# A change to a kernel

A Trainium2 kernel in Tile for eight cores. Each change is traced through the code before it is run; then its result is given, and at the end why.

## The inputs

From the reference program:

~~~python
kernel_name = 'mk_adaln_d1_jaxref_r8_75536b'
~~~

The reference program's inputs, by name, type and shape, before any split over the cores:

~~~text
L0_attn_hidden_states: bfloat16 [8, 256, 256]
L0_attn_wq: bfloat16 [256, 2048]
L0_attn_wk: bfloat16 [256, 512]
L0_attn_wv: bfloat16 [256, 512]
L0_attn_wo: bfloat16 [2048, 256]
L0_attn_query_scale: bfloat16 [128]
L0_attn_key_scale: bfloat16 [128]
L0_ffn_Wg: bfloat16 [8, 256, 256]
L0_ffn_Wu: bfloat16 [8, 256, 256]
L0_ffn_Wd: bfloat16 [8, 256, 256]
L0_ffn_Ga: bfloat16 [2, 256, 64]
L0_ffn_Gb: bfloat16 [2, 64, 256]
L0_ffn_Ua: bfloat16 [2, 256, 64]
L0_ffn_Ub: bfloat16 [2, 64, 256]
L0_ffn_Da: bfloat16 [2, 256, 64]
L0_ffn_Db: bfloat16 [2, 64, 256]
L0_ffn_Wr: bfloat16 [256, 8]
L0_ffn_temperature: bfloat16 [1]
L0_c: bfloat16 [8, 256]
L0_wmod: bfloat16 [256, 1536]
~~~

## The kernel

This version passes the check below.

~~~python
import math
import ml_dtypes
import numpy as np
import concourse.bass as bass
from concourse import mybir
from concourse.libnrt import PhysicalAddress, get_dma_mask_from_physical, logical_to_physical_core_id
BF = mybir.dt.bfloat16
FH = mybir.dt.float16
F32 = mybir.dt.float32
U32 = mybir.dt.uint32
A = mybir.AluOpType
AF = mybir.ActivationFunctionType
AX = mybir.AxisListType
ORDER = """
bn0 silu0 ba0 expw csh bn1 ba1 csl rsa csb_ mp.a rsb mr.a m1.a idb x32_ xh1 xh0 qkg_ pT1 pT0 hT1 hT0 A.k xl_ A.q01 raw.k cnt_ sq.k A.q00 m2.k m1.k
raw.q01 pwv_ ad.k px_ sqa.q01 m1.q01 wvT_ A.q11 m2.q01 ad.q01 M.0 raw.q11 pow.q01 red.k sqa.q11 m1.q11 pow.k eps.q01 rn.q01 m2.q11 ad.q11 raw.q00
pow.q11 eps.k rn.k hb1 sq.q00 A.q10 m2.q00 qn.k eps.q11 Me.0 rn.q11 mp.b m1.q00 raw.q10 M.1 mr.b m1.b red.q00 sqa.q10 qn.q01 m2.q10 C.k m1.q10 Av
pow.q00 ad.q10 Me.1 T.k ad.q00 C.q01 ev T.q01 pow.q10 rp.ga wrf_ S.03 eps.q00 re.ga rn.q00 pw.1 rs.ga th.03 qn.q00 pw.0 eps.q10 rn.q10 rt.ga w16.1
S.02 ru.ga ex.03 rp.gb base.1 th.02 pm.03 ex.02 qn.q10 w16.0 pm.02 re.gb C.q00 rs.gb mk.02 T.q00 C.q10 mk.03 rt.gb pv1.02 T.q10 base.0 S.00 rc1.02
ru.gb pv0.02 th.00 S.11 rc0.02 hb2 dv1.02 ex.00 S.01 dv0.02 pv1.03 qn.q11 th.01 pv0.03 rc1.03 dv1.03 U.1 rc0.03 ex.01 dv0.03 pa.02 pm.00 C.q11 aT.02
pm.01 U.0 mk.00 th.11 T.q11 mk.01 pv0.00 ex.11 pv1.00 rc0.00 dv0.00 S.12 pm.11 wo.02 th.12 rc1.00 pa.03 mk.11 dv1.00 S.13 aT.03 pv1.01 ex.12 S.10
rc1.01 dv1.01 pv0.01 th.10 pm.12 wo.03 rc0.01 pa.00 th.13 mk.12 dv0.01 pv0.12 aT.00 ex.13 rc0.12 wo.00 dv0.12 pv1.12 ex.10 pm.13 pa.01 rc1.12 mk.13
aT.01 dv1.12 silu_warm pm.10 pv1.13 wo.01 mk.10 rc1.13 dv1.13 pa.12 x1a.0 aT.12 pv0.10 x1b.0 wo.12 rc0.10 dv0.10 pv1.10 bn.0 pv0.13 rc1.10 dv1.10
rc0.13 pa.10 dv0.13 aT.10 ba.0 pa.13 rs.0 wo.10 aT.13 pv0.11 xn.0 tp.0 rc0.11 dv0.11 wo.13 h2f.0 pv1.11 h2.0 pl.0 rc1.11 tl.0 dv1.11 gu2.0 u.0 inh.0
z1.0 z2.0 ua.0 pa.11 ub.0 si2.0 rup.0 gu3.0 fb.0 f2.0 aT.11 mu2.0 wo.11 fz.0 si3.0 w0.0 ws.0 gu1.0 no.0 x1a.1 x1b.1 bn.1 la.0 si1.0 ba.1 mu3.0 rs.1
l1.0 mx.0 gu0.0 ix.0 ixf.0 xn.1 fs.0 fd.0 fm.0 ma.0 mb.0 mc.0 w1.0 tp.1 fr.0 si0.0 wt.0 mu1.0 pb1.0 h2f.1 wb1.0 mu0.0 pl.1 h2.1 pb0.0 tl.1 we3.0 gu1.1
u.1 wb0.0 ua.1 ub.1 inh.1 z1.1 we0.0 gu2.1 z2.1 si1.1 rup.1 fb.1 fz.1 mx.1 mu1.1 la.1 si2.1 ld.0 fs.1 ix.1 ixf.1 gu3.1 dl.0 ma.1 mb.1 l1.1 mu2.1 f2.1
gu0.1 w0.1 si3.1 ws.1 no.1 fd.1 fm.1 fr.1 mu3.1 dn0.0 mc.1 si0.1 w1.1 wt.1 db.0 we1.0 pb1.1 mu0.1 pb0.1 wb1.1 dn3.0 we2.0 wb0.1 we3.1 dn1.0 we2.1
dn2.0 we0.1 we1.1 ld.1 y1.0 dn0.1 dl.1 y2.0 dn1.1 send.0 db.1 dn3.1 dn2.1 y1.1 y2.1 send.1
"""
def input_shard_spec():
    return {
        "L0_attn_hidden_states": (("core_a", "core_b", "hbm"), None, None),
        "L0_c": (("core_a", "core_b", "hbm"), None),
    }
def _tables():
    S, D, W = 256, 128, 128
    half = D // 2
    inv = 1.0 / 10000.0 ** (np.arange(half, dtype=np.float32) / half)
    ang = np.outer(np.arange(S, dtype=np.float32), inv)
    cos = np.concatenate([np.cos(ang), np.cos(ang)], -1)
    sin = np.concatenate([np.sin(ang), -np.sin(ang)], -1)
    tok = lambda t: t.reshape(2, 128, D).transpose(1, 0, 2).reshape(128, 2 * D)
    pos = np.arange(S)
    win = (np.abs(pos[:, None] - pos[None, :]) <= W).astype(np.float32)
    cnt = win.sum(-1)
    winp = win.reshape(2, 128, S).transpose(1, 0, 2).reshape(128, 2 * S)
    h = np.concatenate([tok(cos), tok(sin), np.eye(128, dtype=np.float32), winp], 1).astype(np.float16)
    f = np.concatenate(
        [
            np.broadcast_to(1.0 / cnt, (128, S)),
            (1.0 / cnt).reshape(2, 128).T,
            cnt.reshape(2, 128).T,
            np.broadcast_to(np.arange(8), (128, 8)),
            np.eye(128),
        ],
        1,
    ).astype(np.float32)
    return h, f
def kernel(tc, ins, outs):
    nc = tc.nc
    v, s, g_, pe, sp = nc.vector, nc.scalar, nc.gpsimd, nc.tensor, nc.sync
    out = outs[0]
    tab_h, tab_f = _tables()
    d_h = nc.inline_tensor(tab_h, name="tab_h")
    d_f = nc.inline_tensor(tab_f, name="tab_f")
    i = {k[3:]: a for k, a in ins.items()}
    import contextlib
    es = contextlib.ExitStack()
    with es:
        wp = es.enter_context(tc.sbuf_pool(name="w", bufs=1))
        cp = es.enter_context(tc.sbuf_pool(name="c", bufs=1))
        rp = es.enter_context(tc.sbuf_pool(name="r", bufs=2))
        ps = es.enter_context(tc.psum_pool(name="ps", bufs=1))
        def big(name):
            return ps.tile([128, 1024], F32, name=name, tag="big", bufs=2)
        def mid(name, dt=F32):
            return ps.tile([128, 512 if dt == F32 else 1024], dt, name=name, tag="mid", bufs=2)
        warm = wp.tile([128, 1], F32, name="warm")
        v.memset(warm[:], 0.0)
        c_sb = wp.tile([128, 2], BF, name="c_sb")
        wk = wp.tile([128, 2, 512], BF, name="wk")
        tf = wp.tile([128, 396], F32, name="tf")
        qks = wp.tile([128, 2], BF, name="qks")
        x_sb = wp.tile([128, 2, 256], BF, name="x_sb")
        wmod_v = i["wmod"].rearrange("(p k) n -> p k n", k=2)
        wmod = wp.tile([128, 2, 1536], BF, name="wmod")
        th = wp.tile([128, 1152], FH, name="th")
        with tc.manual_schedule():
            s.dma_start(out=c_sb[:], in_=i["c"][0].rearrange("(p k) -> p k", k=2))
            s.dma_start(out=wk[:], in_=i["attn_wk"].rearrange("(k p) n -> p k n", p=128))
            s.activation(warm[:], warm[:], AF.Silu)
            sp.dma_start(out=x_sb[:], in_=i["attn_hidden_states"][0].rearrange("(t p) e -> p t e", p=128))
            sp.dma_start(out=wmod[:, :, 0:512], in_=wmod_v[:, :, 0:512])
            sp.dma_start(out=th[:, 0:640], in_=d_h[:, 0:640])
            sp.dma_start(out=qks[:, 0:1], in_=i["attn_query_scale"].rearrange("(p o) -> p o", o=1))
            sp.dma_start(out=qks[:, 1:2], in_=i["attn_key_scale"].rearrange("(p o) -> p o", o=1))
        wq = wp.tile([128, 2, 2048], BF, name="wq")
        wq_v = i["attn_wq"].rearrange("(k p) n -> p k n", p=128)
        wv = wp.tile([128, 2, 512], BF, name="wv")
        sp.dma_start(out=wq[:, :, 0:1024], in_=wq_v[:, :, 0:1024])
        sp.dma_start(out=wv[:], in_=i["attn_wv"].rearrange("(k p) n -> p k n", p=128))
        sp.dma_start(out=th[:, 640:1152], in_=d_h[:, 640:1152])
        sp.dma_start(out=tf[:], in_=d_f[:, :])
        sp.dma_start(out=wq[:, :, 1024:2048], in_=wq_v[:, :, 1024:2048])
        wo = wp.tile([128, 16, 256], BF, name="wo")
        sp.dma_start(out=wo[:], in_=i["attn_wo"].rearrange("(h p) n -> p h n", p=128))
        sp.dma_start(out=wmod[:, :, 512:1536], in_=wmod_v[:, :, 512:1536])
        wr = wp.tile([128, 2, 8], BF, name="wr")
        sp.dma_start(out=wr[:], in_=i["ffn_Wr"].rearrange("(k p) e -> p k e", p=128))
        temp = wp.tile([128, 1], BF, name="temp")
        sp.dma_start(out=temp[:], in_=i["ffn_temperature"].rearrange("(o p) -> o p", o=1).to_broadcast([128, 1]))
        wg = wp.tile([128, 8, 2, 256], BF, name="wg")
        wu = wp.tile([128, 8, 2, 256], BF, name="wu")
        wd = wp.tile([128, 8, 2, 256], BF, name="wd")
        gu_a = wp.tile([128, 2, 2, 128], BF, name="gu_a")
        gu_b = wp.tile([128, 2, 256], BF, name="gu_b")
        d_a = wp.tile([128, 2, 2, 64], BF, name="d_a")
        d_b = wp.tile([128, 256], BF, name="d_b")
        ev = lambda n: i[n].rearrange("e (k p) f -> p e k f", p=128)
        for lo, hi in ((0, 4), (4, 8)):
            for w_t, nm in ((wg, "ffn_Wg"), (wu, "ffn_Wu"), (wd, "ffn_Wd")):
                sp.dma_start(out=w_t[:, lo:hi], in_=ev(nm)[:, lo:hi])
        for e in range(2):
            sp.dma_start(out=gu_a[:, e, :, 0:64], in_=ev("ffn_Ga")[:, e])
            sp.dma_start(out=gu_a[:, e, :, 64:128], in_=ev("ffn_Ua")[:, e])
        sp.dma_start(out=gu_b[0:64], in_=i["ffn_Gb"].rearrange("e r f -> r e f"))
        sp.dma_start(out=gu_b[64:128], in_=i["ffn_Ub"].rearrange("e r f -> r e f"))
        for e in range(2):
            sp.dma_start(out=d_a[:, e], in_=ev("ffn_Da")[:, e])
        sp.dma_start(out=d_b[:], in_=i["ffn_Db"].rearrange("e r d -> (e r) d"))
        cos_t = th[:, 0:256].rearrange("p (t d) -> p t d", t=2)
        sin_t = th[:, 256:512].rearrange("p (t d) -> p t d", t=2)
        idh = th[:, 512:640]
        win = th[:, 640:1152].rearrange("p (k q) -> p k q", k=2)
        r0_row = tf[:, 0:256]
        r0_col = tf[:, 256:258]
        cnt_col = tf[:, 258:260]
        iota8 = tf[:, 260:268]
        idf = tf[:, 268:396]
        idb = wp.tile([128, 128], BF, name="idb")
        half_c = wp.tile([128, 8], F32, name="half_c")
        v.memset(half_c[:], 0.5)
        nhalf_c = wp.tile([128, 2], F32, name="nhalf_c")
        v.memset(nhalf_c[:], -0.5)
        u_bias = wp.tile([128, 1], F32, name="u_bias")
        v.memset(u_bias[:], (0.5 - 1.0 / math.e) / 0.6)
        T = {}
        def task(f):
            T[f.__name__] = f
            return f
        def reg(name, f):
            T[name] = f
        cs = cp.tile([128, 2], F32, name="cs")
        cs_hl = cp.tile([128, 2, 2], BF, name="cs_hl")
        reg("silu0", lambda: s.activation(cs[:], c_sb[:], AF.Silu))
        reg("expw", lambda: s.activation(warm[:], warm[:], AF.Exp))
        reg("csh", lambda: v.tensor_copy(cs_hl[:, :, 0], cs[:]))
        reg("csl", lambda: v.tensor_tensor(cs_hl[:, :, 1], cs[:], cs_hl[:, :, 0], op=A.subtract))
        reg("idb", lambda: v.tensor_copy(idb[:], idh))
        def mod_cols(cols, name):
            n = len(cols)
            pm = mid("pm_" + name)
            for j, c0 in enumerate(cols):
                for k in range(2):
                    pe.matmul(pm[:, 2 * j : 2 * j + 2], wmod[:, k, c0 : c0 + 128], cs_hl[:, k, :], start=(k == 0), stop=(k == 1), skip_group_check=True)
            return pm
        def mod_cols2(pm, m):
            n = m.shape[1]
            v.tensor_reduce(m[:], pm[:, 0 : 2 * n].rearrange("p (n h) -> p n h", h=2), axis=AX.X, op=A.add)
        mA = cp.tile([128, 4], F32, name="mA")
        mB = cp.tile([128, 4], F32, name="mB")
        pm_ = {}
        def mod_tasks(n, m, cols):
            def p():
                pm_[n] = mod_cols(cols, n)
            reg("mp." + n, p)
            reg("mr." + n, lambda: mod_cols2(pm_[n], m))
            reg("m1." + n, lambda: v.tensor_scalar(m[:, 2:4], m[:, 2:4], 1.0, None, op0=A.add))
        mod_tasks("a", mA, [0, 128, 256, 384])
        mod_tasks("b", mB, [768, 896, 1024, 1152])
        mv1 = cp.tile([128, 2, 2], F32, name="mv1")
        st1 = cp.tile([128, 2, 6], F32, name="st1")
        rs1 = cp.tile([128, 2], F32, name="rs1")
        xh = cp.tile([128, 2, 256], FH, name="xh")
        hT = cp.tile([128, 2, 256], FH, name="hT")
        pT_ = {}
        for t in range(2):
            reg("bn%d" % t, lambda t=t: v.bn_stats(st1[:, t], x_sb[:, t]))
            reg("ba%d" % t, lambda t=t: v.bn_aggr(mv1[:, t], st1[:, t]))
            reg("xh%d" % t, lambda t=t: v.tensor_scalar(xh[:, t], x_sb[:, t], mv1[:, t, 0:1], rs1[:, t : t + 1], op0=A.subtract, op1=A.mult))
        reg("rsa", lambda: g_.tensor_scalar(rs1[:], mv1[:, :, 1], 1e-5, None, op0=A.add))
        reg("rsb", lambda: g_.tensor_tensor(rs1[:], rs1[:], nhalf_c[:, 0:2], op=A.pow))
        def pT(k):
            pT_[k] = mid("pTx", FH)
            for t in range(2):
                pe.transpose(pT_[k][:, t * 128 : t * 128 + 128], xh[:, t, k * 128 : k * 128 + 128], idh)
        reg("pT0", lambda: pT(0))
        reg("pT1", lambda: pT(1))
        reg("hT0", lambda: s.activation(hT[:, 0], pT_[0][:, 0:256], AF.Identity, bias=mA[:, 0:1], scale=mA[:, 2:3]))
        reg("hT1", lambda: v.tensor_scalar(hT[:, 1], pT_[1][:, 0:256], mA[:, 3:4], mA[:, 1:2], op0=A.mult, op1=A.add))
        x32 = cp.tile([128, 2, 256], F32, name="x32")
        xl = cp.tile([128, 2, 256], FH, name="xl")
        @task
        def x32_():
            for t in range(2):
                g_.tensor_scalar(x32[:, t], x_sb[:, t], mv1[:, t, 0:1], rs1[:, t : t + 1], op0=A.subtract, op1=A.mult)
        @task
        def xl_():
            g_.tensor_tensor(xl[:], x32[:], xh[:], op=A.subtract)
        qk_g = cp.tile([128, 1], F32, name="qk_g")
        cs_b = cp.tile([128, 4, 128], BF, name="cs_b")
        @task
        def qkg_():
            v.tensor_tensor(qk_g[:], qks[:, 0:1], qks[:, 1:2], op=A.mult)
        @task
        def csb_():
            v.tensor_copy(cs_b[:], cs_hl[:].rearrange("p k h -> p (k h)")[:, :, None].to_broadcast([128, 4, 128]))
        b_, raw_, sq_, m1_, m2_, ss_, nr_, rn_, qn_, pq_, T_ = ({} for _ in range(11))
        def chunk(c):
            cos8 = cos_t[:, :, None, :].to_broadcast([128, 2, 4, 128]) if c == "k" else cos_t[:, int(c[1])][:, None, :].to_broadcast([128, 8, 128])
            sin8 = sin_t[:, :, None, :].to_broadcast([128, 2, 4, 128]) if c == "k" else sin_t[:, int(c[1])][:, None, :].to_broadcast([128, 8, 128])
            shp = (lambda a: a[:].rearrange("p (t h) d -> p t h d", t=2)) if c == "k" else (lambda a: a[:])
            def A_():
                b = big("b_" + c)
                for n in range(2):
                    t = n if c == "k" else int(c[1])
                    w_ap = wk if c == "k" else wq[:, :, (2 * int(c[2]) + n) * 512 : (2 * int(c[2]) + n) * 512 + 512]
                    for k in range(2):
                        pe.matmul(b[:, n * 512 : n * 512 + 512], hT[:, k, t * 128 : t * 128 + 128], w_ap[:, k], start=(k == 0), stop=(k == 1))
                b_[c] = b
            def raw():
                raw_[c] = rp.tile([128, 8, 128], FH, name="raw", bufs=3)
                s.activation(raw_[c][:].rearrange("p h d -> p (h d)"), b_[c][:], AF.Copy)
            def sq():
                sq_[c] = rp.tile([128, 8, 128], F32, name="sq", bufs=3)
                s.activation(sq_[c][:], raw_[c][:], AF.Square)
            def sqa():
                j_ = rp.tile([128, 8, 128], BF, name="sqj", bufs=2)
                ss_[c] = rp.tile([128, 8], F32, name="ss", bufs=3)
                for h in range(8):
                    s.activation(j_[:, h], raw_[c][:, h], AF.Square, accum_out=ss_[c][:, h : h + 1])
            def m1():
                m1_[c] = rp.tile([128, 8, 128], FH, name="m1", bufs=3)
                v.tensor_tensor(shp(m1_[c]), shp(raw_[c]), cos8, op=A.mult)
            def m2():
                m2_[c] = rp.tile([128, 8, 128], FH, name="m2", bufs=3)
                v.tensor_tensor(shp(m2_[c]), shp(raw_[c]), sin8, op=A.mult)
            def ad():
                f1, f2 = m1_[c], m2_[c]
                v.tensor_tensor(f1[:, :, 0:64], f1[:, :, 0:64], f2[:, :, 64:128], op=A.add)
                v.tensor_tensor(f1[:, :, 64:128], f1[:, :, 64:128], f2[:, :, 0:64], op=A.add)
            def red():
                ss_[c] = rp.tile([128, 8], F32, name="ss", bufs=3)
                v.tensor_reduce(ss_[c][:], sq_[c][:], axis=AX.X, op=A.add)
            def pow_():
                nr_[c] = rp.tile([128, 8], F32, name="nr", bufs=3)
                g_.tensor_tensor(nr_[c][:], ss_[c][:], half_c[:], op=A.pow)
            def eps():
                v.tensor_scalar(nr_[c][:], nr_[c][:], 1e-6, None, op0=A.add)
            def rn():
                rn_[c] = rp.tile([128, 8], F32, name="rn", bufs=3)
                v.reciprocal(rn_[c][:], nr_[c][:])
            def qn():
                qn_[c] = rp.tile([128, 8, 128], FH, name="qn", bufs=3)
                g_.tensor_tensor(qn_[c][:], m1_[c][:], rn_[c][:][:, :, None].to_broadcast([128, 8, 128]), op=A.mult)
            def qnv():
                qn_[c] = rp.tile([128, 8, 128], FH, name="qn", bufs=3)
                for h in range(8):
                    v.tensor_scalar(qn_[c][:, h], m1_[c][:, h], rn_[c][:, h : h + 1], None, op0=A.mult)
            def C_():
                pq_[c] = mid("pq_" + c, FH)
                for h in range(8):
                    pe.transpose(pq_[c][:, h * 128 : h * 128 + 128], qn_[c][:, h, :], idh)
            def T__():
                T_[c] = cp.tile([128, 8, 128], FH, name="T_" + c)
                of = T_[c][:].rearrange("p h q -> p (h q)")
                if c == "k":
                    s.activation(of, pq_[c][:], AF.Copy, scale=qk_g[:])
                else:
                    v.tensor_copy(of, pq_[c][:])
            def Ta():
                T_[c] = cp.tile([128, 8, 128], FH, name="T_" + c)
                s.activation(T_[c][:].rearrange("p h q -> p (h q)"), pq_[c][:], AF.Copy)
            for nm, f in (("A", A_), ("raw", raw), ("sq", sq), ("sqa", sqa), ("m1", m1), ("m2", m2), ("ad", ad), ("red", red), ("pow", pow_), ("eps", eps), ("rn", rn), ("qn", qn), ("qnv", qnv), ("C", C_), ("T", T__), ("Ta", Ta)):
                reg(nm + "." + c, f)
        for c in ("k", "q00", "q01", "q10", "q11"):
            chunk(c)
        v1 = cp.tile([128, 2, 4, 130], FH, name="v1")
        w16 = cp.tile([128, 2, 4, 130], FH, name="w16")
        base = cp.tile([128, 2, 4, 128], F32, name="base")
        pw_ = {}
        @task
        def cnt_():
            g_.memset(v1[:, :, :, 128:129], 1.0)
            for t in range(2):
                g_.tensor_copy(w16[:, t, :, 128:129], cnt_col[:, t : t + 1][:, :, None].to_broadcast([128, 4, 1]))
        @task
        def Av():
            b = big("b_v")
            for t in range(2):
                for k in range(2):
                    pe.matmul(b[:, t * 512 : t * 512 + 512], hT[:, k, t * 128 : t * 128 + 128], wv[:, k], start=(k == 0), stop=(k == 1))
            b_["v"] = b
        @task
        def ev():
            s.activation(v1[:, :, :, 0:128], b_["v"][:].rearrange("p (t h d) -> p t h d", t=2, h=4), AF.Copy)
        def win_sum(t):
            def pw():
                pw_[t] = mid("pw%d" % t)
                for k in range(2):
                    pe.matmul(pw_[t][:], win[:, k, t * 128 : t * 128 + 128], v1[:, k, :, 0:128], start=(k == 0), stop=(k == 1))
            def w16f():
                s.activation(w16[:, t, :, 0:128], pw_[t][:].rearrange("p (h d) -> p h d", h=4), AF.Copy)
            def basef():
                g_.tensor_scalar(base[:, t], w16[:, t, :, 0:128], r0_col[:, t : t + 1], None, op0=A.mult)
            reg("pw.%d" % t, pw)
            reg("w16.%d" % t, w16f)
            reg("base.%d" % t, basef)
        win_sum(0)
        win_sum(1)
        hb = cp.tile([128, 2, 256], F32, name="hb")
        wvT = cp.tile([128, 4, 256], BF, name="wvT")
        M32 = cp.tile([128, 2, 256], F32, name="M32")
        pu_ = {}
        @task
        def px_():
            px = pu_["px"] = mid("px")
            for e in range(2):
                n = 0
                for src in (xh, xl):
                    for k in range(2):
                        pe.matmul(px[:, e * 256 : e * 256 + 256], src[:, k, e * 128 : e * 128 + 128], win[:, k, :], start=(n == 0), stop=(n == 3))
                        n += 1
        @task
        def hb1():
            v.tensor_tensor(hb[:], pu_["px"][:].rearrange("p (e q) -> p e q", e=2), r0_row[:, None, :].to_broadcast([128, 2, 256]), op=A.mult)
        @task
        def hb2():
            for e in range(2):
                g_.tensor_scalar(hb[:, e], hb[:, e], mA[:, 2 + e : 3 + e], mA[:, e : e + 1], op0=A.mult, op1=A.add)
        @task
        def pwv_():
            p = pu_["pwv"] = mid("pwv", BF)
            for k in range(2):
                for h in range(4):
                    pe.transpose(p[:, h * 256 + k * 128 : h * 256 + k * 128 + 128], wv[:, k, h * 128 : h * 128 + 128], idb[:])
        @task
        def wvT_():
            v.tensor_copy(wvT[:].rearrange("p h e -> p (h e)"), pu_["pwv"][:])
        def m_half(e):
            def M():
                pu_[e] = mid("pM")
                for h in range(16):
                    pe.matmul(pu_[e][:, 0:256], wvT[:, h // 4, e * 128 : e * 128 + 128], wo[:, h, :], start=(h == 0), stop=(h == 15))
            def Me():
                s.activation(M32[:, e], pu_[e][:, 0:256], AF.Copy)
            reg("M.%d" % e, M)
            reg("Me.%d" % e, Me)
        m_half(0)
        m_half(1)
        row = {}
        def mod_row(c0, name):
            def p():
                pm = pu_[name] = mid("pr_" + name)
                for k in range(2):
                    for h in range(2):
                        pe.matmul(pm[:, 0:256], cs_b[:, 2 * k + h, :], wmod[:, k, c0 : c0 + 256], start=(k == 0 and h == 0), stop=(k == 1 and h == 1))
            r = row[name] = cp.tile([128, 256], F32, name="row_" + name)
            sg = cp.tile([128, 256], F32, name="sg_" + name)
            ab = cp.tile([128, 256], F32, name="ab_" + name)
            reg("rp." + name, p)
            reg("re." + name, lambda: s.activation(ab[:], pu_[name][:, 0:256], AF.Abs))
            reg("rs." + name, lambda: v.tensor_scalar(sg[:], pu_[name][:, 0:256], 0.0, 2.0, op0=A.is_ge, op1=A.mult))
            reg("rt." + name, lambda: v.tensor_scalar(sg[:], sg[:], -1.0, None, op0=A.add))
            reg("ru." + name, lambda: v.scalar_tensor_tensor(r[:], ab[:], 0.25, sg[:], op0=A.max, op1=A.mult))
        mod_row(512, "ga")
        mod_row(1280, "gb")
        rt = cp.tile([128, 1], F32, name="rt")
        wrf = cp.tile([128, 2, 8], F32, name="wrf")
        @task
        def wrf_():
            v.reciprocal(rt[:], temp[:])
            v.tensor_scalar(wrf[:], wr[:], rt[:], None, op0=A.mult)
        acc_, S_, t_, e_, p_, pv_, rsm_, dev_, pa_, aT_ = ({} for _ in range(10))
        def tok_tile(t):
            def U():
                acc_[t] = ps.tile([128, 512], F32, name="acc%d" % t, tag="acc", bufs=2)
                for e in range(2):
                    pe.matmul(acc_[t][:, 0:256], hb[:, e, t * 128 : t * 128 + 128], M32[:, e, :], start=(e == 0), stop=False, skip_group_check=True)
            reg("U.%d" % t, U)
        def unit(t, g):
            u = "%d%d" % (t, g)
            nq = "q%d%d" % (t, g // 2)
            def S():
                S_[u] = big("S")
                for k in range(2):
                    pe.matmul(S_[u][:, k * 512 : k * 512 + 512], T_["k"][:, k * 4 + g, :], T_[nq][:, (g % 2) * 4 : (g % 2) * 4 + 4, :], start=True, stop=True)
            def th_():
                t_[u] = rp.tile([128, 1024], F32, name="t32", bufs=2)
                s.activation(t_[u][:], S_[u][:], AF.Tanh, scale=1.0 / (50.0 * math.sqrt(128.0)))
            def ex():
                e_[u] = rp.tile([128, 1024], F32, name="e32", bufs=2)
                s.activation(e_[u][:], t_[u][:], AF.Exp, scale=50.0)
            def pm():
                p_[u] = rp.tile([128, 2, 4, 128], FH, name="p16", bufs=3)
                v.tensor_scalar(p_[u][:].rearrange("p k h q -> p (k h q)"), e_[u][:], -1.0, None, op0=A.add)
            def mk():
                k = 1 - t
                a = p_[u][:, k]
                g_.affine_select(a, a, pattern=[[0, 4], [-1 if t else 1, 128]], compare_op=A.is_ge, fill=0.0, base=0, channel_multiplier=1 if t else -1)
            def pv(x):
                p = pv_[u, x] = mid("pv")
                pvv = p[:, 0:258].rearrange("p (h d) -> p h d", h=2)
                pe.matmul(pvv, idh, w16[:, t, g, 0:129][:, None, :].to_broadcast([128, 2, 129]), start=True, stop=False, skip_group_check=True)
                for k in (t, 1 - t):
                    for h in range(2):
                        pe.matmul(pvv[:, h, :], p_[u][:, k, 2 * x + h, :], v1[:, k, g, 0:129], start=False, stop=(k == 1 - t), skip_group_check=True)
            def rc(x):
                rsm_[u, x] = rp.tile([128, 2], F32, name="rsm", bufs=4)
                v.reciprocal(rsm_[u, x][:], pv_[u, x][:, 0:258].rearrange("p (h d) -> p h d", h=2)[:, :, 128])
            def dv(x):
                if u not in dev_:
                    dev_[u] = rp.tile([128, 4, 128], FH, name="dev", bufs=3)
                pvv = pv_[u, x][:, 0:258].rearrange("p (h d) -> p h d", h=2)
                for h in range(2):
                    v.scalar_tensor_tensor(dev_[u][:, 2 * x + h, :], pvv[:, h, 0:128], rsm_[u, x][:, h : h + 1], base[:, t, g, :], op0=A.mult, op1=A.subtract)
            def pa():
                pa_[u] = mid("pa", FH)
                for h in range(4):
                    pe.transpose(pa_[u][:, h * 128 : h * 128 + 128], dev_[u][:, h, :], idh)
            def aT():
                aT_[u] = rp.tile([128, 4, 128], FH, name="aT", bufs=3)
                s.activation(aT_[u][:].rearrange("p h q -> p (h q)"), pa_[u][:, 0:512], AF.Copy)
            def aTv():
                aT_[u] = rp.tile([128, 4, 128], FH, name="aT", bufs=3)
                v.tensor_copy(aT_[u][:].rearrange("p h q -> p (h q)"), pa_[u][:, 0:512])
            def wo_():
                for h in range(4):
                    pe.matmul(acc_[t][:, 0:256], aT_[u][:, h, :], wo[:, g * 4 + h, :], start=False, stop=(g == 3 and h == 3), skip_group_check=True)
            for nm, f in (("S", S), ("th", th_), ("ex", ex), ("pm", pm), ("mk", mk), ("pa", pa), ("aT", aT), ("aTv", aTv), ("wo", wo_)):
                reg(nm + "." + u, f)
            for x in range(2):
                reg("pv%d.%s" % (x, u), lambda x=x: pv(x))
                reg("rc%d.%s" % (x, u), lambda x=x: rc(x))
                reg("dv%d.%s" % (x, u), lambda x=x: dv(x))
        for t in range(2):
            tok_tile(t)
            for g in range(4):
                unit(t, g)
        LOW, CEN = 0.5 - math.log(4.0 / 3.0), 1.0 / math.e
        def tail(t):
            sm = lambda n, w=8, dt=F32: cp.tile([128, w], dt, name="%s_%d" % (n, t))
            x1 = sm("x1", 256)
            st, mv, rs = sm("st", 6), sm("mv", 2), sm("rs", 1)
            xn = sm("xn", 256)
            h2 = cp.tile([128, 2, 128], BF, name="h2_%d" % t)
            h2f = cp.tile([128, 2, 128], F32, name="h2f_%d" % t)
            D = {}
            R = lambda n, f: reg("%s.%d" % (n, t), f)
            cols = lambda k: (mB[:, k : k + 1], mB[:, 2 + k : 3 + k])
            R("x1a", lambda: v.tensor_tensor(x1[:], acc_[t][:, 0:256], row["ga"][:], op=A.mult))
            R("x1b", lambda: v.tensor_tensor(x1[:], x1[:], x_sb[:, t], op=A.add))
            R("bn", lambda: v.bn_stats(st[:], x1[:]))
            R("ba", lambda: v.bn_aggr(mv[:], st[:]))
            def rs_():
                g_.tensor_scalar(rs[:], mv[:, 1:2], 1e-5, None, op0=A.add)
                g_.tensor_tensor(rs[:], rs[:], nhalf_c[:, 0:1], op=A.pow)
            R("rs", rs_)
            R("xn", lambda: v.tensor_scalar(xn[:], x1[:], mv[:, 0:1], rs[:], op0=A.subtract, op1=A.mult))
            def tp():
                D["p"] = mid("pT2")
                for k in range(2):
                    pe.transpose(D["p"][:, k * 128 : k * 128 + 128], xn[:, k * 128 : k * 128 + 128], idf)
            R("tp", tp)
            def h2f_():
                for k in range(2):
                    b, sc = cols(k)
                    v.tensor_scalar(h2f[:, k], D["p"][:, k * 128 : k * 128 + 128], sc, b, op0=A.mult, op1=A.add)
            R("h2f", h2f_)
            R("h2", lambda: s.activation(h2[:], h2f[:], AF.Copy))
            def pl():
                D["l"] = mid("pl")
                for k in range(2):
                    pe.matmul(D["l"][:, 0:8], h2f[:, k], wrf[:, k, :], start=(k == 0), stop=(k == 1))
            R("pl", pl)
            tl, u, inh, z, ua, rup, fb, mx, fz, f2, w0, ixf, ma, mb = (sm(n) for n in ("tl", "u", "inh", "z", "ua", "rup", "fb", "mx", "fz", "f2", "w0", "ixf", "ma", "mb"))
            ix = sm("ix", 8, U32)
            ws, no, fs = sm("ws", 1), sm("no", 1), sm("fs", 1)
            wtb = sm("wtb", 8, BF)
            R("tl", lambda: s.activation(tl[:], D["l"][:, 0:8], AF.Tanh, scale=0.5))
            R("u", lambda: s.activation(u[:], tl[:], AF.Tanh, scale=0.5 / 0.6, bias=u_bias[:]))
            R("inh", lambda: v.tensor_scalar(inh[:], tl[:], 0.5, 0.5, op0=A.mult, op1=A.add))
            R("z1", lambda: v.tensor_scalar(z[:], inh[:], LOW, None, op0=A.is_ge))
            R("z2", lambda: v.scalar_tensor_tensor(z[:], inh[:], 0.5, z[:], op0=A.is_le, op1=A.mult))
            R("ua", lambda: v.scalar_tensor_tensor(ua[:], u[:], -1.0, u[:], op0=A.mult, op1=A.max))
            R("ub", lambda: v.tensor_scalar(ua[:], ua[:], 1.0, None, op0=A.add))
            R("rup", lambda: v.reciprocal(rup[:], ua[:]))
            R("fb", lambda: v.tensor_scalar(fb[:], rup[:], 2.0, -1.0, op0=A.mult, op1=A.add))
            R("mx", lambda: v.max(mx[:], fb[:]))
            R("fz", lambda: v.tensor_tensor(fz[:], fb[:], z[:], op=A.mult))
            R("f2", lambda: v.tensor_tensor(f2[:], fb[:], fb[:], op=A.mult))
            R("ix", lambda: v.max_index(ix[:], mx[:], fb[:]))
            R("w0", lambda: v.tensor_tensor(w0[:], f2[:], fz[:], op=A.mult))
            R("ixf", lambda: v.tensor_copy(ixf[:, 0:2], ix[:, 0:2]))
            R("ws", lambda: v.tensor_reduce(ws[:], w0[:], axis=AX.X, op=A.add))
            R("ma", lambda: v.scalar_tensor_tensor(ma[:], iota8, ixf[:, 0:1], fb[:], op0=A.is_equal, op1=A.mult))
            R("mb", lambda: v.scalar_tensor_tensor(mb[:], iota8, ixf[:, 1:2], fb[:], op0=A.is_equal, op1=A.mult))
            R("no", lambda: v.tensor_scalar(no[:], ws[:], 1e-8, None, op0=A.is_lt))
            R("fs", lambda: v.tensor_tensor(fs[:], mx[:, 0:1], mx[:, 1:2], op=A.add))
            R("mc", lambda: v.tensor_tensor(ma[:], ma[:], mb[:], op=A.add))
            R("fd", lambda: v.scalar_tensor_tensor(fs[:], fs[:], no[:], ws[:], op0=A.mult, op1=A.add))
            R("w1", lambda: v.scalar_tensor_tensor(w0[:], ma[:], no[:], w0[:], op0=A.mult, op1=A.add))
            R("fm", lambda: v.tensor_scalar(fs[:], fs[:], 1e-8, None, op0=A.max))
            R("fr", lambda: v.reciprocal(fs[:], fs[:]))
            R("wt", lambda: v.tensor_scalar(wtb[:], w0[:], fs[:], None, op0=A.mult))
            wb = cp.tile([128, 8, 128], BF, name="wb_%d" % t)
            def pb(q):
                D["b", q] = mid("pb")
                for e in range(4):
                    n = q * 4 + e
                    pe.matmul(D["b", q][:, e * 128 : e * 128 + 128], wtb[:, n : n + 1].to_broadcast([128, 128]), idb[:], start=(e == 0), stop=True, skip_group_check=True)
            for q in range(2):
                R("pb%d" % q, lambda q=q: pb(q))
                R("wb%d" % q, lambda q=q: s.activation(wb[:, q * 4 : q * 4 + 4, :].rearrange("p e q -> p (e q)"), D["b", q][:], AF.Copy))
            l1 = [cp.tile([128, 128], BF, name="l1_%d%d" % (t, e)) for e in range(2)]
            dl = cp.tile([128, 128], BF, name="dl_%d" % t)
            sg_, m_ = {}, {}
            def la():
                D["la"] = mid("pl1")
                for e in range(2):
                    for k in range(2):
                        pe.matmul(D["la"][:, e * 128 : e * 128 + 128], gu_a[:, e, k, :], h2[:, k, :], start=(k == 0), stop=(k == 1))
            R("la", la)
            def l1f():
                for e in range(2):
                    s.activation(l1[e][:], D["la"][:, e * 128 : e * 128 + 128], AF.Copy)
            R("l1", l1f)
            def gu(p):
                b = D["gu", p] = big("ffn")
                for half, wt_, lr in ((0, wg, slice(0, 64)), (1, wu, slice(64, 128))):
                    for n in range(2):
                        e = 2 * p + n
                        for ft in range(2):
                            c0 = half * 512 + n * 256 + ft * 128
                            fs_ = slice(ft * 128, ft * 128 + 128)
                            for k in range(2):
                                pe.matmul(b[:, c0 : c0 + 128], wt_[:, e, k, fs_], h2[:, k, :], start=(k == 0), stop=(k == 1 and p > 0))
                            if p == 0:
                                pe.matmul(b[:, c0 : c0 + 128], gu_b[lr, e, fs_], l1[e][lr, :], start=False, stop=True)
            def si(p):
                sg_[p] = rp.tile([128, 512], BF, name="sgate", bufs=3)
                s.activation(sg_[p][:], D["gu", p][:, 0:512], AF.Silu)
            def mu(p):
                m_[p] = cp.tile([128, 2, 2, 128], BF, name="mid_%d%d" % (t, p))
                v.tensor_tensor(m_[p][:].rearrange("p e f q -> p (e f q)"), D["gu", p][:, 512:1024], sg_[p][:], op=A.mult)
            def we(p):
                v.tensor_tensor(m_[p][:], m_[p][:], wb[:, 2 * p : 2 * p + 2, :][:, :, None, :].to_broadcast([128, 2, 2, 128]), op=A.mult)
            def dn(p):
                if p == 0:
                    D["acc"] = ps.tile([128, 512], F32, name="accF%d" % t, tag="acc", bufs=2)
                for n in range(2):
                    for ft in range(2):
                        pe.matmul(D["acc"][:, 0:256], m_[p][:, n, ft, :], wd[:, 2 * p + n, ft, :], start=(p == 0 and n == 0 and ft == 0), stop=(p == 3 and n == 1 and ft == 1), skip_group_check=True)
            for p in range(4):
                R("gu%d" % p, lambda p=p: gu(p))
                R("si%d" % p, lambda p=p: si(p))
                R("mu%d" % p, lambda p=p: mu(p))
                R("we%d" % p, lambda p=p: we(p))
                R("dn%d" % p, lambda p=p: dn(p))
            def ld():
                D["ld"] = mid("pl2")
                for e in range(2):
                    rows = slice(64 * e, 64 * e + 64)
                    for ft in range(2):
                        pe.matmul(D["ld"][rows, 0:128], d_a[:, e, ft, :], m_[0][:, e, ft, :], start=(ft == 0), stop=(ft == 1), skip_group_check=True)
            R("ld", ld)
            R("dl", lambda: s.activation(dl[:], D["ld"][:, 0:128], AF.Copy))
            R("db", lambda: pe.matmul(D["acc"][:, 0:256], dl[:], d_b[:], start=False, stop=False, skip_group_check=True))
            y = sm("y", 256)
            R("y1", lambda: v.tensor_tensor(y[:], D["acc"][:, 0:256], row["gb"][:], op=A.mult))
            R("y2", lambda: v.tensor_tensor(yo[:, t], y[:], x1[:], op=A.add))
        yo = cp.tile([128, 2, 256], BF, name="yo")
        tail(0)
        tail(1)
        reg("silu_warm", lambda: s.activation(warm[:], warm[:], AF.Silu))
        got = [cp.tile([128, 7, 256], BF, name="got%d" % t) for t in range(2)]
        out_v = out.rearrange("r (t p) e -> t p r e", p=128)
        def send(cc, t):
            for arm in tc.SwitchCoreId([mybir.EngineType.Pool, mybir.EngineType.SP]):
                first = arm.logical - arm.logical % 8
                phys = [logical_to_physical_core_id(first + r, arm.node_id_4) for r in range(8)]
                rank = arm.logical % 8
                if rank == 0:
                    if t == 0:
                        cc.wait_entry_barrier(synchronizes=[got[0][:], got[1][:]])
                    sp.dma_start(out=out_v[t, :, 0], in_=yo[:, t])
                    n = sum(get_dma_mask_from_physical(phys[r], phys[0]).bit_count() for r in range(1, 8))
                    cc.wait_inc(cc.sems[t], n, acquire=[got[t][:]])
                    sp.dma_start(out=out_v[t, :, 1:8], in_=got[t][:])
                else:
                    to = PhysicalAddress.from_phys(phys[0], node_id=arm.node_id_4)
                    cc.remote_dma(
                        got[t][:, rank - 1],
                        yo[:, t],
                        remote_sem=cc.sems[t],
                        pid=to.pnc,
                        routing_id=to.rid,
                        dma_engine_mask=get_dma_mask_from_physical(phys[rank], phys[0]),
                    )
        with tc.collective(replica_groups=[list(range(8))], shared_outs=[got[0][:], got[1][:]], sems=2) as cc:
            reg("send.0", lambda: send(cc, 0))
            reg("send.1", lambda: send(cc, 1))
            with tc.manual_schedule():
                for n in ORDER.split():
                    with nc.named_scope("T_" + n):
                        T[n]()
~~~

## The check

Each version is built for the chip and then run in the instruction-level simulator with its race detector on. The run must end, and the outputs must be finite and agree with the reference within bounds. A version can fail by a data race, a semaphore race, a deadlock, NaN or inf, wrong values, a read of memory that it has not written, or a refusal by the build. The simulator fills memory that was never written with NaN and refuses most reads of bytes that still belong to an earlier tile. Tile gives a tile its slot at its first write; tiles of one tag take their slots in the order in which the code first writes them, while other ready work may be reordered; a deadlock over slots is found when the kernel is built. The race detector takes semaphore waits and drains, with what follows from them, as order. Queue order serves between TensorE's matmuls and transposes, except in the row-tile case below; on another engine it does not order a compute instruction's write after an earlier compute instruction's read, whatever the distance. It also counts as data races, when nothing orders them, two engines on one PSUM bank and 32-partition quadrant, reads included; two matmuls from different row tiles of one tiling mode into one bank and quadrant; and two Pool instructions in which different Q7 cores both read or both write the same 16 partitions, the cores being counted from each operand's start partition. A wait on an engine's compute instruction covers its earlier compute instructions. Most reads of SBUF or PSUM bytes last written under another tensor's name are refused, padding included.

## Change 1, to the kernel above

~~~diff
--- before.py
+++ after.py
@@ -12,21 +12,21 @@
 AF = mybir.ActivationFunctionType
 AX = mybir.AxisListType
 ORDER = """
-bn0 silu0 ba0 expw csh bn1 ba1 csl rsa csb_ mp.a rsb mr.a m1.a idb x32_ xh1 xh0 qkg_ pT1 pT0 hT1 hT0 A.k xl_ A.q01 raw.k cnt_ sq.k A.q00 m2.k m1.k
-raw.q01 pwv_ ad.k px_ sqa.q01 m1.q01 wvT_ A.q11 m2.q01 ad.q01 M.0 raw.q11 pow.q01 red.k sqa.q11 m1.q11 pow.k eps.q01 rn.q01 m2.q11 ad.q11 raw.q00
-pow.q11 eps.k rn.k hb1 sq.q00 A.q10 m2.q00 qn.k eps.q11 Me.0 rn.q11 mp.b m1.q00 raw.q10 M.1 mr.b m1.b red.q00 sqa.q10 qn.q01 m2.q10 C.k m1.q10 Av
-pow.q00 ad.q10 Me.1 T.k ad.q00 C.q01 ev T.q01 pow.q10 rp.ga wrf_ S.03 eps.q00 re.ga rn.q00 pw.1 rs.ga th.03 qn.q00 pw.0 eps.q10 rn.q10 rt.ga w16.1
-S.02 ru.ga ex.03 rp.gb base.1 th.02 pm.03 ex.02 qn.q10 w16.0 pm.02 re.gb C.q00 rs.gb mk.02 T.q00 C.q10 mk.03 rt.gb pv1.02 T.q10 base.0 S.00 rc1.02
-ru.gb pv0.02 th.00 S.11 rc0.02 hb2 dv1.02 ex.00 S.01 dv0.02 pv1.03 qn.q11 th.01 pv0.03 rc1.03 dv1.03 U.1 rc0.03 ex.01 dv0.03 pa.02 pm.00 C.q11 aT.02
-pm.01 U.0 mk.00 th.11 T.q11 mk.01 pv0.00 ex.11 pv1.00 rc0.00 dv0.00 S.12 pm.11 wo.02 th.12 rc1.00 pa.03 mk.11 dv1.00 S.13 aT.03 pv1.01 ex.12 S.10
-rc1.01 dv1.01 pv0.01 th.10 pm.12 wo.03 rc0.01 pa.00 th.13 mk.12 dv0.01 pv0.12 aT.00 ex.13 rc0.12 wo.00 dv0.12 pv1.12 ex.10 pm.13 pa.01 rc1.12 mk.13
-aT.01 dv1.12 silu_warm pm.10 pv1.13 wo.01 mk.10 rc1.13 dv1.13 pa.12 x1a.0 aT.12 pv0.10 x1b.0 wo.12 rc0.10 dv0.10 pv1.10 bn.0 pv0.13 rc1.10 dv1.10
-rc0.13 pa.10 dv0.13 aT.10 ba.0 pa.13 rs.0 wo.10 aT.13 pv0.11 xn.0 tp.0 rc0.11 dv0.11 wo.13 h2f.0 pv1.11 h2.0 pl.0 rc1.11 tl.0 dv1.11 gu2.0 u.0 inh.0
-z1.0 z2.0 ua.0 pa.11 ub.0 si2.0 rup.0 gu3.0 fb.0 f2.0 aT.11 mu2.0 wo.11 fz.0 si3.0 w0.0 ws.0 gu1.0 no.0 x1a.1 x1b.1 bn.1 la.0 si1.0 ba.1 mu3.0 rs.1
-l1.0 mx.0 gu0.0 ix.0 ixf.0 xn.1 fs.0 fd.0 fm.0 ma.0 mb.0 mc.0 w1.0 tp.1 fr.0 si0.0 wt.0 mu1.0 pb1.0 h2f.1 wb1.0 mu0.0 pl.1 h2.1 pb0.0 tl.1 we3.0 gu1.1
-u.1 wb0.0 ua.1 ub.1 inh.1 z1.1 we0.0 gu2.1 z2.1 si1.1 rup.1 fb.1 fz.1 mx.1 mu1.1 la.1 si2.1 ld.0 fs.1 ix.1 ixf.1 gu3.1 dl.0 ma.1 mb.1 l1.1 mu2.1 f2.1
-gu0.1 w0.1 si3.1 ws.1 no.1 fd.1 fm.1 fr.1 mu3.1 dn0.0 mc.1 si0.1 w1.1 wt.1 db.0 we1.0 pb1.1 mu0.1 pb0.1 wb1.1 dn3.0 we2.0 wb0.1 we3.1 dn1.0 we2.1
-dn2.0 we0.1 we1.1 ld.1 y1.0 dn0.1 dl.1 y2.0 dn1.1 send.0 db.1 dn3.1 dn2.1 y1.1 y2.1 send.1
+pe_warm bn1 bn0 silu0 ba0 ba1 expw csh rsa csl csb_ rsb pe_wfree mp.a idb mr.a x32_ xh0 xh1 qkg_ m1.a pT0 pT1 hT0 hT1 A.k xl_ raw.k sq.k m2.k A.q01
+m1.k red.k A.q00 raw.q01 cnt_ ad.k pow.k px_ raw.q00 m1.q01 m2.q01 sq.q01 A.q10 hb1 sq.q00 red.q01 Av hb2 raw.q10 red.q00 pwv_ pow.q01 ev A.q11 eps.k
+rn.k wvT_ sqa.q10 pow.q00 pw.1 eps.q01 rn.q01 ad.q01 M.0 m2.q00 qn.q01 eps.q00 rn.q00 w16.1 m1.q00 raw.q11 qnv.k pw.0 Me.0 pow.q10 m1.q11 w16.0 C.q01
+sqa.q11 m2.q11 M.1 T.q01 base.0 eps.q10 rn.q10 ad.q11 ad.q00 pow.q11 C.k Me.1 m1.q10 rp.ga T.k wrf_ U.1 m2.q10 qn.q00 re.ga eps.q11 rn.q11 rs.ga S.02
+ad.q10 S.03 th.02 rt.ga mp.b qn.q11 ru.ga C.q00 mr.b th.03 m1.b rp.gb T.q00 U.0 re.gb ex.03 rs.gb qn.q10 S.01 rt.gb ru.gb ex.02 C.q11 pm.03 S.00 T.q11
+th.01 mk.03 C.q10 pm.02 base.1 th.00 pv1.03 T.q10 S.13 rc1.03 ex.00 dv1.03 pv0.03 mk.02 S.10 rc0.03 dv0.03 th.13 pv0.02 pm.00 pv1.02 ex.01 rc0.02 S.11
+mk.00 dv0.02 rc1.02 th.11 dv1.02 pv1.00 rc1.00 pa.02 dv1.00 ex.11 aTv.02 pv0.00 pm.01 ex.13 pa.03 wo.02 rc0.00 mk.01 dv0.00 th.10 aTv.03 pa.00 pm.11
+pv0.01 aT.00 pm.13 S.12 mk.11 ex.10 pv1.01 rc0.01 mk.13 dv0.01 wo.00 th.12 rc1.01 pm.10 pv1.13 dv1.01 wo.03 mk.10 ex.12 rc1.13 pa.01 dv1.13 aT.01
+pm.12 pv0.10 silu_warm pv0.11 rc0.10 mk.12 dv0.10 wo.01 rc0.11 pv1.11 dv0.11 rc1.11 pv1.10 dv1.11 rc1.10 pv0.13 dv1.10 rc0.13 pa.10 dv0.13 aT.10 x1a.0
+pa.13 x1b.0 pv1.12 aT.13 bn.0 wo.10 rc1.12 ba.0 dv1.12 pv0.12 rs.0 pa.11 rc0.12 dv0.12 wo.13 aT.11 xn.0 pa.12 tp.0 aT.12 wo.11 h2f.0 wo.12 h2.0 pl.0
+x1a.1 la.0 tl.0 gu1.0 u.0 inh.0 l1.0 z1.0 z2.0 x1b.1 bn.1 gu0.0 si1.0 ba.1 ua.0 rs.1 ub.0 rup.0 mu1.0 xn.1 gu2.0 fb.0 si0.0 mx.0 fz.0 f2.0 fs.0 ix.0
+w0.0 mu0.0 tp.1 si2.0 ws.0 gu3.0 no.0 h2f.1 fd.0 mu2.0 h2.1 pl.1 fm.0 si3.0 fr.0 ixf.0 gu2.1 mb.0 ma.0 tl.1 u.1 mc.0 mu3.0 la.1 w1.0 si2.1 inh.1 gu3.1
+wt.0 ua.1 z1.1 l1.1 z2.1 mu2.1 pb0.0 ub.1 si3.1 rup.1 gu0.1 fb.1 f2.1 wb0.0 mx.1 fz.1 fs.1 ix.1 ixf.1 ma.1 mb.1 we0.0 mc.1 we1.0 pb1.0 si0.1 ld.0 w0.1
+ws.1 dn0.0 wb1.0 no.1 w1.1 fd.1 dl.0 dn1.0 fm.1 we3.0 fr.1 db.0 wt.1 dn3.0 we2.0 mu0.1 pb0.1 dn2.0 mu3.1 wb0.1 pb1.1 we0.1 gu1.1 wb1.1 y1.0 y2.0 we3.1
+dn0.1 send.0 si1.1 we2.1 ld.1 mu1.1 dn2.1 dl.1 db.1 we1.1 dn3.1 dn1.1 y1.1 y2.1 send.1
 """
 def input_shard_spec():
     return {
@@ -78,6 +78,8 @@
             return ps.tile([128, 512 if dt == F32 else 1024], dt, name=name, tag="mid", bufs=2)
         warm = wp.tile([128, 1], F32, name="warm")
         v.memset(warm[:], 0.0)
+        idle = wp.tile([128, 512], BF, name="idle")
+        v.memset(idle[:], 0.0)
         c_sb = wp.tile([128, 2], BF, name="c_sb")
         wk = wp.tile([128, 2, 512], BF, name="wk")
         tf = wp.tile([128, 396], F32, name="tf")
@@ -114,7 +116,8 @@
         wu = wp.tile([128, 8, 2, 256], BF, name="wu")
         wd = wp.tile([128, 8, 2, 256], BF, name="wd")
         gu_a = wp.tile([128, 2, 2, 128], BF, name="gu_a")
-        gu_b = wp.tile([128, 2, 256], BF, name="gu_b")
+        gu_b = wp.tile([128, 2, 2, 256], BF, name="gu_b")
+        g_.memset(gu_b[:], 0.0)
         d_a = wp.tile([128, 2, 2, 64], BF, name="d_a")
         d_b = wp.tile([128, 256], BF, name="d_b")
         ev = lambda n: i[n].rearrange("e (k p) f -> p e k f", p=128)
@@ -124,8 +127,8 @@
         for e in range(2):
             sp.dma_start(out=gu_a[:, e, :, 0:64], in_=ev("ffn_Ga")[:, e])
             sp.dma_start(out=gu_a[:, e, :, 64:128], in_=ev("ffn_Ua")[:, e])
-        sp.dma_start(out=gu_b[0:64], in_=i["ffn_Gb"].rearrange("e r f -> r e f"))
-        sp.dma_start(out=gu_b[64:128], in_=i["ffn_Ub"].rearrange("e r f -> r e f"))
+        sp.dma_start(out=gu_b[0:64, 0], in_=i["ffn_Gb"].rearrange("e r f -> r e f"))
+        sp.dma_start(out=gu_b[64:128, 1], in_=i["ffn_Ub"].rearrange("e r f -> r e f"))
         for e in range(2):
             sp.dma_start(out=d_a[:, e], in_=ev("ffn_Da")[:, e])
         sp.dma_start(out=d_b[:], in_=i["ffn_Db"].rearrange("e r d -> (e r) d"))
@@ -151,6 +154,12 @@
             return f
         def reg(name, f):
             T[name] = f
+        def pe_warm(n):
+            b = big("b_warm")
+            for _ in range(n):
+                pe.matmul(b[:, 0:512], idle[:, 0:128], idle[:], start=True, stop=True)
+        reg("pe_wfree", lambda: None)
+        reg("pe_warm", lambda: pe_warm(9))
         cs = cp.tile([128, 2], F32, name="cs")
         cs_hl = cp.tile([128, 2, 2], BF, name="cs_hl")
         reg("silu0", lambda: s.activation(cs[:], c_sb[:], AF.Silu))
@@ -360,12 +369,12 @@
         m_half(0)
         m_half(1)
         row = {}
-        def mod_row(c0, name):
+        def mod_row(c0, name, parts):
             def p():
                 pm = pu_[name] = mid("pr_" + name)
                 for k in range(2):
-                    for h in range(2):
-                        pe.matmul(pm[:, 0:256], cs_b[:, 2 * k + h, :], wmod[:, k, c0 : c0 + 256], start=(k == 0 and h == 0), stop=(k == 1 and h == 1))
+                    for h in range(parts):
+                        pe.matmul(pm[:, 0:256], cs_b[:, 2 * k + h, :], wmod[:, k, c0 : c0 + 256], start=(k == 0 and h == 0), stop=(k == 1 and h == parts - 1))
             r = row[name] = cp.tile([128, 256], F32, name="row_" + name)
             sg = cp.tile([128, 256], F32, name="sg_" + name)
             ab = cp.tile([128, 256], F32, name="ab_" + name)
@@ -374,8 +383,8 @@
             reg("rs." + name, lambda: v.tensor_scalar(sg[:], pu_[name][:, 0:256], 0.0, 2.0, op0=A.is_ge, op1=A.mult))
             reg("rt." + name, lambda: v.tensor_scalar(sg[:], sg[:], -1.0, None, op0=A.add))
             reg("ru." + name, lambda: v.scalar_tensor_tensor(r[:], ab[:], 0.25, sg[:], op0=A.max, op1=A.mult))
-        mod_row(512, "ga")
-        mod_row(1280, "gb")
+        mod_row(512, "ga", 2)
+        mod_row(1280, "gb", 1)
         rt = cp.tile([128, 1], F32, name="rt")
         wrf = cp.tile([128, 2, 8], F32, name="wrf")
         @task
@@ -476,9 +485,9 @@
             def h2f_():
                 for k in range(2):
                     b, sc = cols(k)
-                    v.tensor_scalar(h2f[:, k], D["p"][:, k * 128 : k * 128 + 128], sc, b, op0=A.mult, op1=A.add)
+                    s.activation(h2f[:, k], D["p"][:, k * 128 : k * 128 + 128], AF.Identity, bias=b, scale=sc)
             R("h2f", h2f_)
-            R("h2", lambda: s.activation(h2[:], h2f[:], AF.Copy))
+            R("h2", lambda: v.tensor_copy(h2[:], h2f[:]))
             def pl():
                 D["l"] = mid("pl")
                 for k in range(2):
@@ -538,7 +547,7 @@
             R("l1", l1f)
             def gu(p):
                 b = D["gu", p] = big("ffn")
-                for half, wt_, lr in ((0, wg, slice(0, 64)), (1, wu, slice(64, 128))):
+                for half, wt_ in ((0, wg), (1, wu)):
                     for n in range(2):
                         e = 2 * p + n
                         for ft in range(2):
@@ -547,7 +556,7 @@
                             for k in range(2):
                                 pe.matmul(b[:, c0 : c0 + 128], wt_[:, e, k, fs_], h2[:, k, :], start=(k == 0), stop=(k == 1 and p > 0))
                             if p == 0:
-                                pe.matmul(b[:, c0 : c0 + 128], gu_b[lr, e, fs_], l1[e][lr, :], start=False, stop=True)
+                                pe.matmul(b[:, c0 : c0 + 128], gu_b[:, half, e, fs_], l1[e][:], start=False, stop=True)
             def si(p):
                 sg_[p] = rp.tile([128, 512], BF, name="sgate", bufs=3)
                 s.activation(sg_[p][:], D["gu", p][:, 0:512], AF.Silu)
~~~

### Trace

**Step 1. The hunks in order.**
- `ORDER`: every task after the first is re-sequenced; `pe_warm`, `pe_wfree`, `sq.q01`, `red.q01`, `qnv.k` and two `aTv` come in. This touches every rotating tag: PSUM `big`, `mid`, `acc` (2 each) and SBUF `raw`, `sq`, `ss`, `m1`, `m2`, `qn`, `t32`, `e32`, `p16`, `dev`, `aT`, `sgate`.
- `idle`: new [128, 512] BF tile, 1 KiB per partition, zeroed by VectorE.
- `gu_b`: [128, 2, 256] becomes [128, 2, 2, 256], memset on Pool, with two DMAs into separate halves.
- `pe_warm`: nine matmuls into a `big` tile.
- `mod_row`: a `parts` argument; "gb" uses 1, so only the high half of `cs_hl`.
- `h2f` moves to ScalarE and `h2` to VectorE.
- `gu`: the low-rank matmul now contracts over 128 rows.

**Step 2. New operands.** `idle` is written by `v.memset(idle[:], 0.0)` before `pe_warm` reads it; the output `b[:, 0:512]` fills exactly one 2 KiB bank. `s.activation(h2f..., AF.Identity, bias=b, scale=sc)` reads PSUM on ScalarE with [128, 1] F32 operands, which the Trainium skill allows as per-partition pointers. `qnv.k` is a VectorE `tensor_scalar` with a per-partition F32 scalar. All legal.

**Step 3. Does `gu_b` give the same sum?** For half 0, rows 0:64 hold Gb and rows 64:128 the memset zeros; `l1[e][:]` rows 64:128 are finite and meet zeros. For half 1 the roles swap. Both DMAs write the same tile name as the memset, so Tile sees the write-after-write. The value is unchanged, and each matmul's two operands still share one row tile.

**Step 4. `mod_row(1280, "gb", 1)`.** Start is at k=0,h=0 and stop at k=1,h=0, so the group closes. The dropped term is the bf16 remainder of `cs`, about 2^-9 relative. A gate whose sign sits within that of zero could flip between ±0.25. The bounds are not printed; this remains a small risk, not a finding.

**Step 5. `big`, two slots.** The sequence is warm, k, q01, q00, q10, v, q11, S.02, S.03, S.01, S.00, S.13, S.10, S.11, S.12, gu1.0, gu0.0, gu2.0, gu3.0, gu2.1, gu3.1, gu0.1, gu1.1. First trips: A.q00 follows `raw.k`, and A.q10 follows `raw.q01`. Middle: S.13 follows `th.01`, S.12 follows `th.10`. Last: gu1.1 follows `mu3.1`. Each slot is free beforehand.

**Step 6. `mid` and `acc`.** C.k follows `T.q01`; mp.b follows `T.k`; pv1.03 follows `T.q11`; pv1.11 follows `dv0.10`; ld.1 follows `wb0.1`. For `acc`, dn0.0 follows `x1a.1`, which follows wo.10, wo.13, wo.11 and wo.12. Every release stands earlier in `ORDER`.

**Step 7. Front-end SBUF tags, three slots each.** raw.q10 follows sq.k, m1.k and m2.k. ss: sqa.q10 follows pow.k. rn.q10 follows qnv.k. m1.q11 follows qnv.k, and m2.q11 follows ad.k. qn.q11 follows C.q01. The `sq` tag holds just k, q01, q00. These all close.

**Step 8. `t32`, two slots.** Could th.13 be stuck, since ex.01 comes after it? Live tiles then are 01 and 00, but ex.00 precedes th.13 and frees one. Slots need not rotate strictly: in the passing order pm.10 is written before any `pv*.11`, using the slot freed by unit 12. So this closes. `e32`: ex.11 has 01 live, then pm.01 precedes ex.13; closes too.

**Step 9. `p16`, `bufs=3`.** The first write is `pm`, and the last readers are both `pv0` and `pv1` of the unit. `pm` order: 03, 02, 00, 01, 11, 13, 10, 12.
- pm.00: pv1.03 and pv0.03 have come; live {02, 00}.
- pm.01: pv0.02 and pv1.02 have come; live {00, 01}.
- pm.11: pv1.00 and pv0.00 have come; live {01, 11}.
- pm.13: live {01, 11, 13}, full.
- pm.10: pv0.01 and pv1.01 have come; live {11, 13, 10}, full.
- pm.12: between pm.10 and pm.12 the order has "pv1.13 dv1.01 wo.03 mk.10 ex.12 rc1.13 pa.01 dv1.13 aT.01". Only pv1.13 is there; pv0.13 is still to come, and so are both of 10 and both of 11. No slot is free.

**Step 10. Can the engines resolve it while keeping the written order?** pm.12 is a VectorE instruction. It needs one of: pv0.11 with pv1.11, pv0.10 with pv1.10, or pv0.13. On TensorE, pv0.10 and pv0.11 can run (dv1.13 and aT.01 precede pm.12) and take both `mid` slots. The next, pv1.11, needs a `mid` slot, so it waits for `rc0.10`/`dv0.10` or `rc0.11`/`dv0.11`. These are VectorE tasks listed after pm.12: "pm.12 pv0.10 silu_warm pv0.11 rc0.10 mk.12 dv0.10 wo.01 rc0.11 pv1.11". pv1.10 and pv0.13 stand behind pv1.11 on TensorE. So VectorE waits for TensorE, which waits for VectorE: a cycle.

**Step 11. Could reordering save it?** If rc0.10 and dv0.10 were lifted above pm.12, then pv1.11 would run and free unit 11. Those tasks stand inside `with tc.manual_schedule():`, which by its name and use holds the listed order. The scheduler's treatment of it is not printed, so some chance remains.

**Step 12. Remaining tags.** `dev`: at dv0.11 live {13, 10, 11}, and dv1.12 follows pa.10 and pa.13. `aT`: wo.10 precedes aT.11. `sgate`: si3.0 follows mu1.0. The tail chains (ixf before ma/mb, we0 before ld, dn0 before db) hold. `send.0` follows y2.0. Only `p16` breaks.

**Step 13. Weighing.** The slot cycle at pm.12 holds under the listed order and would be met when the kernel is built, before any value is computed; the weakened gate would show only afterwards. The forecast is a deadlock over the `p16` slots: three live tiles, and a fourth first write whose releases are queued behind it.

Verdict before the run: it deadlocks (chance of passing: 12 in 100).

### Result

The version deadlocked.

~~~text
concourse.bass_interp.DeadlockException: Deadlock detected!
Tile p16_1034 (needed by I-1035, InstTensorScalarPtr from kernel.py::416) is waiting for a slot of tag 'p16' (without tag= or offset=, a tile's tag is its name) of pool 'r' (bufs=3); all of that tag's slots are held by p16_943, p16_956, p16_995.
Tile pv_1070 (needed by I-1071, InstMatmult from kernel.py::424) is waiting for a slot of tag 'mid' of pool 'ps' (bufs=2); all of that tag's slots are held by pv_1037, pv_1046.
If the tiles on a line above must be live at the same time, raise bufs= for their tag or give some of them another tag.
Core 0, ins I-1054, InstReciprocal from kernel.py::430 deadlocked waiting for instruction I-1035, InstTensorScalarPtr from kernel.py::416 to start in instruction I-1054
Core 0, ins I-1056, InstTensorScalarAffineSelect from kernel.py::420 deadlocked waiting for instruction I-1035, InstTensorScalarPtr from kernel.py::416 to complete in instruction I-1056
Core 0, ins I-1059, InstTensorScalarPtr from kernel.py::436 deadlocked waiting for instruction I-1054, InstReciprocal from kernel.py::430 to complete in instruction I-1059
Core 0, ins I-1060, InstTensorScalarPtr from kernel.py::436 deadlocked waiting for instruction I-1054, InstReciprocal from kernel.py::430 to complete in instruction I-1060
Core 0, ins I-1060, InstTensorScalarPtr from kernel.py::436 deadlocked waiting for instruction I-1059, InstTensorScalarPtr from kernel.py::436 to start in instruction I-1060
Core 0, ins I-1068, InstReciprocal from kernel.py::430 deadlocked waiting for instruction I-1060, InstTensorScalarPtr from kernel.py::436 to start in instruction I-1068
Core 0, ins I-1068, InstReciprocal from kernel.py::430 deadlocked waiting for instruction I-1054, InstReciprocal from kernel.py::430 to start in instruction I-1068
Core 0, ins I-1072, InstMatmult from kernel.py::427 deadlocked waiting for instruction I-1071, InstMatmult from kernel.py::424 to start in instruction I-1072
[cut]
~~~

## Trying a fix

Step 9 names this fault and step 10 its cycle: p16_1034, for I-1035, is pm.12, and pv_1070 is pv1.11 behind pv_1037 and pv_1046. The message is cut. Units 11, 13 and 10 fill bufs=3; placing pm.12 after pv1.11 frees one without more SBUF.

~~~diff
--- before.py
+++ after.py
@@ -21,5 +21,5 @@
 mk.00 dv0.02 rc1.02 th.11 dv1.02 pv1.00 rc1.00 pa.02 dv1.00 ex.11 aTv.02 pv0.00 pm.01 ex.13 pa.03 wo.02 rc0.00 mk.01 dv0.00 th.10 aTv.03 pa.00 pm.11
 pv0.01 aT.00 pm.13 S.12 mk.11 ex.10 pv1.01 rc0.01 mk.13 dv0.01 wo.00 th.12 rc1.01 pm.10 pv1.13 dv1.01 wo.03 mk.10 ex.12 rc1.13 pa.01 dv1.13 aT.01
-pm.12 pv0.10 silu_warm pv0.11 rc0.10 mk.12 dv0.10 wo.01 rc0.11 pv1.11 dv0.11 rc1.11 pv1.10 dv1.11 rc1.10 pv0.13 dv1.10 rc0.13 pa.10 dv0.13 aT.10 x1a.0
+pv0.10 silu_warm pv0.11 rc0.10 dv0.10 wo.01 rc0.11 pv1.11 pm.12 mk.12 dv0.11 rc1.11 pv1.10 dv1.11 rc1.10 pv0.13 dv1.10 rc0.13 pa.10 dv0.13 aT.10 x1a.0
 pa.13 x1b.0 pv1.12 aT.13 bn.0 wo.10 rc1.12 ba.0 dv1.12 pv0.12 rs.0 pa.11 rc0.12 dv0.12 wo.13 aT.11 xn.0 pa.12 tp.0 aT.12 wo.11 h2f.0 wo.12 h2.0 pl.0
 x1a.1 la.0 tl.0 gu1.0 u.0 inh.0 l1.0 z1.0 z2.0 x1b.1 bn.1 gu0.0 si1.0 ba.1 ua.0 rs.1 ub.0 rup.0 mu1.0 xn.1 gu2.0 fb.0 si0.0 mx.0 fz.0 f2.0 fs.0 ix.0
~~~

`dv0.10` now precedes pm.12 and gives pv1.11 its `mid` slot; pv1.11 is then the last reader of unit 11, so pm.12 finds two live `p16` tiles. mk.12 still precedes both `pv` tasks of unit 12, and no memory is added. The later `mid`, `aT`, `dev`, `big` and `acc` turns recount as closed. A bound hidden behind the deadlock, above all the one-part gate of "gb", is the main remaining risk, and a small one. Chance of passing: 88 in 100.

The patched version passed the check.

The run confirms that `pm.12` after `pv1.11` breaks the cycle, and that no second fault stood behind it in the check; the patched version was not run on a chip. For the check, the patch cures the fault: a tile's last reader now precedes the write that needs its slot. It gives up the early place of `pm.12` and `mk.12` and keeps the rest of the change.

## Why change 1 failed

Tile gives a tile its slot at its first write, and keeps the written order among tiles of one tag. Inside `tc.manual_schedule()`, which also holds the listed order on each engine, a first write that finds every slot taken is safe only if the readers that free one of the slots do not wait for work queued behind it. Before the change, with the same three slots, `pv0.12` and `pv1.12` stood before `pm.13` and `pm.10`, so at most units 11, 13 and 10 were live.

On a chip. The build stops while the instructions are being ordered, so no program exists and nothing reaches a chip.

The trace in hindsight. The forecast of the deadlock was right, by the right cause. Steps 9 and 10 decided it.

Step 1, "every task after the first is re-sequenced", is false: `y1.1 y2.1 send.1` ends both orders, and `bn0` itself moves. Its list of every rotating tag also leaves out `sqj`, `nr`, `rn` and `rsm`. Step 9, "live {00, 01}" at `pm.01`, is false: `pv1.00` and `pv0.00` both precede it, leaving {01}; the later counts stand.

Step 11 left open whether the scheduler would lift the later tasks; the first result shows that it did not. Step 4's doubt about the gate is settled for this check: the patched version keeps `mod_row(1280, "gb", 1)` and passes. How near any gate came to zero is not shown.

To carry over. When a task order is rewritten over unchanged slot counts, count for each tag the tiles whose last reader is still to come at each first write. Where they already fill the slots, check that for at least one of them the remaining readers do not wait for work queued behind that write.
